# A change to a kernel

A Trainium2 kernel in Tile for eight cores. Each change is traced through the code before it is run; then its result is given, and at the end why.

## The inputs

From the reference program:

~~~python
kernel_name = 'mk_macaron_d1_jaxref_r8_3975e0'
_drawn_inputs = setup_float32
def setup_float32(seed: int=0):
    np.random.seed(seed)
    _w = jnp.asarray
    def _L0_attn_setup():
        import jax, jax.numpy as jnp
        import numpy as np
        HEADS = 16
        KV_HEADS = 4
        DIM_HEAD = 128
        DIM = 256
        ROPE_BASE = 10000.0
        def rotate_half(t):
            t1, t2 = jnp.split(t, 2, axis=-1)
            return jnp.concatenate((-t2, t1), axis=-1)
        def apply_rotary(t, cos, sin):
            return t * cos + rotate_half(t) * sin
        key = jax.random.key(0)
        ks = jax.random.split(key, 6)
        b, n = (4, 128)
        s = 1.0 / np.sqrt(DIM)
        x = jax.random.normal(ks[0], (b, n, DIM), dtype=jnp.float32)
        Wq = jax.random.normal(ks[1], (DIM, HEADS * DIM_HEAD), dtype=jnp.float32) * s
        Wk = jax.random.normal(ks[2], (DIM, KV_HEADS * DIM_HEAD), dtype=jnp.float32) * s
        Wv = jax.random.normal(ks[3], (DIM, KV_HEADS * DIM_HEAD), dtype=jnp.float32) * s
        Wo = jax.random.normal(ks[4], (HEADS * DIM_HEAD, DIM), dtype=jnp.float32) * s
        head_scale = 1.0 + 0.02 * jax.random.normal(ks[5], (1, HEADS, 1, 1), dtype=jnp.float32)
        return {'x': x, 'Wq': Wq, 'Wk': Wk, 'Wv': Wv, 'Wo': Wo, 'head_scale': head_scale}
    _L0_attn_in = _L0_attn_setup()
    def _L0_ffn_setup():
        import jax, jax.numpy as jnp
        import numpy as np
        D_MODEL = 256
        D_EXPERT = 1024
        EPS = 1e-08
        def ternary_quant(w):
            scale = jnp.mean(jnp.abs(w)) + EPS
            q = jnp.clip(jnp.round(w / scale), -1.0, 1.0) * scale
            return w + jax.lax.stop_gradient(q - w)
        key = jax.random.key(0)
        k_x, k_up, k_gate, k_down = jax.random.split(key, 4)
        std_in = 1.0 / np.sqrt(D_MODEL)
        std_exp = 1.0 / np.sqrt(D_EXPERT)
        return {'x': jax.random.normal(k_x, (4, 256, D_MODEL), dtype=jnp.float32), 'W_up': jax.random.normal(k_up, (D_EXPERT, D_MODEL), dtype=jnp.float32) * std_in, 'W_gate': jax.random.normal(k_gate, (D_EXPERT, D_MODEL), dtype=jnp.float32) * std_in, 'W_down': jax.random.normal(k_down, (D_MODEL, D_EXPERT), dtype=jnp.float32) * std_exp}
    _L0_ffn_in = _L0_ffn_setup()
    _d = {'L0_attn_x': _L0_attn_in['x'], 'L0_attn_Wq': _L0_attn_in['Wq'], 'L0_attn_Wk': _L0_attn_in['Wk'], 'L0_attn_Wv': _L0_attn_in['Wv'], 'L0_attn_Wo': _L0_attn_in['Wo'], 'L0_attn_head_scale': _L0_attn_in['head_scale'], 'L0_ffn_W_up': _L0_ffn_in['W_up'], 'L0_ffn_W_gate': _L0_ffn_in['W_gate'], 'L0_ffn_W_down': _L0_ffn_in['W_down']}
    _x0 = _d['L0_attn_x']
    _d['L0_attn_x'] = jax.random.normal(jax.random.fold_in(jax.random.key(0), 1), (16, 256, 256), dtype=_x0.dtype)
    del _x0
    return _d
def setup_float32(seed=0):
    import zlib
    import numpy as np
    out = dict(_drawn_inputs(seed))
    spreads = {}
    factors = {}
    for name, (base, spread) in spreads.items():
        noise = np.random.default_rng([zlib.crc32(name.encode()), seed]).standard_normal(out[name].shape)
        drawn = base * np.exp(spread * noise) if base else spread * noise
        out[name] = jnp.asarray(drawn.astype(out[name].dtype))
    for name, factor in factors.items():
        out[name] = (out[name] * factor).astype(out[name].dtype)
    return out
def setup_inputs():
    return {k: jnp.asarray(v).astype(jnp.bfloat16) for k, v in setup_float32(0).items()}
~~~

## The kernel

This version passes the check below.

~~~python
import contextlib
import numpy as np
import concourse.bass as bass
import concourse.tile as tile
from concourse import mybir
from concourse.libnrt import TRN2_NUM_CORES_PER_NODE as NODE
from concourse.libnrt import PhysicalAddress, get_dma_mask_from_physical, logical_to_physical_core_id
BF = mybir.dt.bfloat16
F32 = mybir.dt.float32
ALU = mybir.AluOpType
ACTF = mybir.ActivationFunctionType
AX = mybir.AxisListType
def input_shard_spec():
    return {"L0_attn_x": (("core_a", "core_b", "hbm"), None, None)}
def kernel(tc, ins, outs):
    nc = tc.nc
    x = ins["L0_attn_x"]
    out = outs[0]
    PE, ACT, DVE, POOL, SP = nc.tensor, nc.scalar, nc.vector, nc.gpsimd, nc.sync
    import ml_dtypes
    pos = np.arange(256, dtype=np.float32)
    inv = (1.0 / 10000.0 ** (np.arange(0, 128, 2, dtype=np.float32) / 128.0)).astype(np.float32)
    ang = pos[None, :] * np.concatenate([inv, inv])[:, None]
    cs_np = np.stack([np.cos(ang), np.sin(ang)], axis=1).astype(ml_dtypes.bfloat16)
    cs_d = nc.inline_tensor(np.ascontiguousarray(cs_np), name="rope_cs")
    with (
        tc.sbuf_pool(name="const", bufs=1) as cp,
        tc.sbuf_pool(name="work", bufs=3) as wp,
        tc.psum_pool(name="psum", bufs=8) as pp,
    ):
        def ps(shape=(128, 512), dt=F32):
            return pp.tile(list(shape), dt, tag="ps", name="ps")
        x_sb = cp.tile([128, 4, 256], BF, name="x_sb")
        wnat = [[cp.tile([128, 1024], BF, name=f"wnat{m}_{h}") for h in range(2)] for m in range(3)]
        wq = cp.tile([128, 2, 2048], BF, name="wq")
        wk = cp.tile([128, 2, 512], BF, name="wk")
        wkn = cp.tile([128, 2, 512], BF, name="wkn")
        wv = cp.tile([128, 2, 512], BF, name="wv")
        wo = cp.tile([128, 16, 256], BF, name="wo")
        hs = cp.tile([128, 16], BF, name="hs")
        cs = cp.tile([128, 2, 256], BF, name="cs")
        ident = cp.tile([128, 128], BF, name="ident_sb")
        xv = x.rearrange("b (t p) d -> p (b t) d", p=128)
        def load_w(eng, m, h):
            w = ins[("L0_ffn_W_up", "L0_ffn_W_gate", "L0_ffn_W_down")[m]]
            if m < 2:
                eng.dma_start(out=wnat[m][h][:].rearrange("p (t d) -> p t d", t=4),
                              in_=w[h * 512:(h + 1) * 512].rearrange("(t p) d -> p t d", p=128))
            else:
                eng.dma_start(out=wnat[m][h][:], in_=w[h * 128:(h + 1) * 128])
        SP.dma_start(out=x_sb[:, 0:2], in_=xv[:, 0:2])
        load_w(SP, 0, 0)
        load_w(ACT, 0, 1)
        SP.dma_start(out=x_sb[:, 2:4], in_=xv[:, 2:4])
        for m in (1, 2):
            for h in range(2):
                load_w(SP, m, h)
        SP.dma_start(out=cs[:], in_=cs_d[:, :, :])
        SP.dma_start(out=wkn[:], in_=ins["L0_attn_Wk"].rearrange("(t p) d -> p t d", p=128))
        SP.dma_start(out=wv[:], in_=ins["L0_attn_Wv"].rearrange("(t p) d -> p t d", p=128))
        for p in range(2):
            for k in range(2):
                for v in range(2):
                    SP.dma_start(out=wq[:, k, p * 1024:(p + 1) * 1024].rearrange("q (th s f) -> q th s f", th=8, s=2)[:, :, v, :],
                                 in_=ins["L0_attn_Wq"][k * 128:(k + 1) * 128, p * 1024 + v * 512:p * 1024 + (v + 1) * 512].rearrange("q (th f) -> q th f", th=8))
        SP.dma_start(out=hs[:], in_=ins["L0_attn_head_scale"].rearrange("a h b c -> a (h b c)").broadcast_to([128, 16]))
        SP.dma_start(out=wo[:], in_=ins["L0_attn_Wo"].rearrange("(t p) d -> p t d", p=128))
        POOL.memset(ident[:], 0.0)
        POOL.affine_select(out=ident[:], in_=ident[:], pattern=[[-1, 128]], compare_op=ALU.not_equal,
                           fill=1.0, base=0, channel_multiplier=1)
        nhalf = cp.tile([128, 4], F32, name="nhalf")
        POOL.memset(nhalf[:], -0.5)
        ones = cp.tile([128, 128], F32, name="ones")
        DVE.memset(ones[:], 1.0 / 262144.0)
        magic = cp.tile([128, 1], F32, name="magic")
        DVE.memset(magic[:], 192.0)
        one_col = cp.tile([128, 2], BF, name="one_col")
        DVE.memset(one_col[:], 1.0)
        tiny = cp.tile([128, 2], BF, name="tiny")
        DVE.memset(tiny[:], 0.0)
        warm = cp.tile([128, 512], BF, name="warm")
        DVE.memset(warm[:], 0.0)
        vaug = cp.tile([128, 4, 2, 2, 130], BF, name="vaug")
        POOL.memset(vaug[:, :, :, :, 128:130], 1.0)
        every = cp.tile([128, 4, 8, 256], BF, name="every")
        mine = cp.tile([128, 4, 256], BF, name="mine")
        scal = cp.tile([128, 3, 2], F32, name="scal")
        wT = [cp.tile([128, 2, 1024], BF, name="wuT"), cp.tile([128, 2, 1024], BF, name="wgT"),
              cp.tile([128, 8, 256], BF, name="wdT")]
        wacc = [cp.tile([128, 4], F32, name=f"wacc{m}") for m in range(3)]
        wraw = {}
        def w_abs(m, h, col, eng, lo=0, hi=1024):
            w = wnat[m][h][:, lo:hi]
            if eng is ACT:
                junk = wp.tile([128, 1024], BF, name="junk", tag="osb", bufs=3)
                ACT.activation(junk[:, lo:hi], w, ACTF.Abs, accum_out=wacc[m][:, col:col + 1])
            else:
                DVE.tensor_reduce(wacc[m][:, col:col + 1], w, AX.X, ALU.add, apply_absolute_value=True)
        def w_trans(m, h):
            pt = ps([128, 2, 512], BF)
            if m < 2:
                for e in range(4):
                    for k in range(2):
                        PE.transpose(pt[:, k, e * 128:(e + 1) * 128], wnat[m][h][:, e * 256 + k * 128:e * 256 + k * 128 + 128], ident[:])
            else:
                for e in range(8):
                    PE.transpose(pt[:].rearrange("p a b -> p (a b)")[:, e * 128:(e + 1) * 128],
                                 wnat[m][h][:, e * 128:(e + 1) * 128], ident[:])
            wraw[m, h] = pt
        wmask = {}
        def w_mask(m, h, eng):
            a = wmask[m, h] = wp.tile([128, 1024], BF, name="wmask", tag="pT0_1")
            if eng is POOL:
                POOL.scalar_tensor_tensor(a[:], wnat[m][h][:], -1.0, wnat[m][h][:], ALU.mult, ALU.max)
            else:
                DVE.tensor_scalar(a[:].bitcast(mybir.dt.uint16), wnat[m][h][:].bitcast(mybir.dt.uint16), 0x7FFF, None, ALU.bitwise_and)
        def w_sum(m):
            tot = ps([128, 1])
            for c in range(16):
                PE.matmul(tot[:], wmask[m, c // 8][:, (c % 8) * 128:(c % 8) * 128 + 128], one_col[:, 0:1], start=c == 0, stop=c == 15)
            DVE.tensor_copy(wacc[m][:, 0:1], tot[:])
        def w_scale(m, cols):
            tot = ps([128, 1])
            for c in range(cols):
                PE.matmul(tot[:], ones[:], wacc[m][:, c:c + 1], start=c == 0, stop=c == cols - 1)
            DVE.tensor_scalar(scal[:, m, 0:1], tot[:], 1e-8, None, ALU.add)
            DVE.reciprocal(scal[:, m, 1:2], scal[:, m, 0:1])
        wz = {}
        def w_round(m, h, eng, lo=0, hi=512):
            z = wz[m, h, lo] = wp.tile([128, 2, 512], BF, name="z", tag="pT0_0")
            if eng is ACT:
                ACT.activation(z[:, :, 0:hi - lo], wraw[m, h][:, :, lo:hi], ACTF.Identity, bias=magic[:], scale=scal[:, m, 1:2])
            else:
                DVE.tensor_scalar(z[:, :, 0:hi - lo], wraw[m, h][:, :, lo:hi], scal[:, m, 1:2], 192.0, ALU.mult, ALU.add)
        def w_clip(m, h, lo=0, hi=512):
            z = wz[m, h, lo]
            zc = z[:, :, 0:hi - lo]
            DVE.tensor_scalar(zc, zc, 192.0, 1.0, ALU.subtract, ALU.min)
            if m < 2:
                DVE.tensor_scalar(wT[m][:, :, h * 512 + lo:h * 512 + hi], zc, -1.0, None, ALU.max)
            else:
                DVE.tensor_scalar(wT[m][:, :, h * 128:(h + 1) * 128], z[:].rearrange("p a (b c) -> p (a b) c", c=128), -1.0, None, ALU.max)
        cfin = cp.tile([128, 1], F32, name="cfin")
        pow_inst = []
        def ln_s(src, t, st=None):
            if st is None:
                st = wp.tile([128, 2, 6], F32, name="st")
            else:
                st = st[0]
            DVE.bn_stats(st[:, t, :], src[:, t, :])
            if t == 0:
                mv = wp.tile([128, 2, 2], F32, name="mv")
                DVE.bn_aggr(mv[:, 0, :], st[:, 0, :])
                st = (st, mv)
            return st
        def ln_a(src, st=None):
            if st is None:
                st = ln_s(src, 0)
                ln_s(src, 1, st)
            st, mv = st
            DVE.bn_aggr(mv[:, 1, :], st[:, 1, :])
            ve = wp.tile([128, 2], F32, name="ve")
            DVE.tensor_scalar(ve[:], mv[:, :, 1], 1e-5, None, ALU.add)
            rs = wp.tile([128, 2], F32, name="rs")
            pow_inst.append(POOL.tensor_tensor(rs[:], ve[:], nhalf[:, 0:2], ALU.pow))
            return (src, mv, rs)
        def ln_b(s, xn=None):
            src, mv, rs = s
            if xn is None:
                xn = wp.tile([128, 2, 256], BF, name="xn")
            for t in range(2):
                DVE.tensor_scalar(xn[:, t, :], src[:, t, :], mv[:, t, 0:1], rs[:, t:t + 1], ALU.subtract, ALU.mult)
            return xn
        def ln_c(xn, xT=None, eng=None):
            pt = ps([128, 2, 2, 128], BF)
            for t in range(2):
                for k in range(2):
                    PE.transpose(pt[:, k, t, :], xn[:, t, k * 128:(k + 1) * 128], ident[:])
            if xT is None:
                xT = wp.tile([128, 2, 256], BF, name="xT")
            if eng is DVE:
                DVE.tensor_copy(xT[:], pt[:].rearrange("p k t c -> p k (t c)"))
            else:
                ACT.copy(xT[:], pt[:].rearrange("p k t c -> p k (t c)"))
            return xT
        def ffn_up(xT, g, sl):
            pu = ps()
            for e in range(2):
                et = g * 2 + e
                for k in range(2):
                    PE.matmul(pu[:, e * 256:(e + 1) * 256], wT[0][:, k, et * 128:(et + 1) * 128], xT[:, k, :], start=k == 0, stop=k == 1)
            ACT.activation(sl[:, g, :], pu[:], ACTF.Silu, scale=scal[:, 0, 0:1])
        def ffn_gate(xT, g, sl, hT, via_act=False):
            pg = ps()
            for e in range(2):
                et = g * 2 + e
                for k in range(2):
                    PE.matmul(pg[:, e * 256:(e + 1) * 256], wT[1][:, k, et * 128:(et + 1) * 128], xT[:, k, :], start=k == 0, stop=k == 1)
            src = pg
            if via_act:
                src = wp.tile([128, 512], BF, name="gt", bufs=2)
                ACT.copy(src[:], pg[:])
            DVE.tensor_tensor(hT[g][:].rearrange("p a b -> p (a b)"), src[:], sl[:, g, :], ALU.mult)
        def ffn_down(hT, res, dst, ts=(0, 1)):
            for t in ts:
                pd = ps([128, 256])
                for e in range(8):
                    PE.matmul(pd[:], hT[e // 2][:, e % 2, t * 128:(t + 1) * 128], wT[2][:, e, :], start=e == 0, stop=e == 7)
                DVE.scalar_tensor_tensor(dst[:, t, :], pd[:], cfin[:], res[:, t, :], ALU.mult, ALU.add)
        def new_sl():
            return wp.tile([128, 4, 512], BF, name="sl", bufs=2), [wp.tile([128, 2, 256], BF, name=f"hT{g}", bufs=2) for g in range(4)]
        x1a = cp.tile([128, 2, 2, 256], F32, name="x1a")
        x2a = cp.tile([128, 2, 2, 256], F32, name="x2a")
        x1 = [x1a[:, b] for b in range(2)]
        x2 = [x2a[:, b] for b in range(2)]
        xs = [x_sb[:, 2 * b:2 * b + 2, :] for b in range(2)]
        guard_engines = [mybir.EngineType.SP, mybir.EngineType.PE, mybir.EngineType.Activation, mybir.EngineType.DVE, mybir.EngineType.Pool]
        RLO, RHI = 1e-25, 1e25
        stack = contextlib.ExitStack()
        cc = stack.enter_context(tc.collective(replica_groups=[list(range(8))], shared_outs=[every[:]], sems=4))
        def scale_wo(h):
            for q in (4 * h, 4 * h + 2):
                POOL.tensor_tensor(wo[:, q:q + 2, :], wo[:, q:q + 2, :],
                                   hs[:, q:q + 2].unsqueeze(2).broadcast_to([128, 2, 256]), ALU.mult)
        ms_region = tc.manual_schedule(engines={mybir.EngineType.PE, mybir.EngineType.Activation,
                                                mybir.EngineType.DVE, mybir.EngineType.Pool})
        ms_region.__enter__()
        sl0, hT0 = new_sl()
        sl1, hT1 = new_sl()
        ACT.activation(tiny[:], tiny[:], ACTF.Silu)
        pwarm = ps()
        for _ in range(8):
            PE.matmul(pwarm[:], warm[:, 0:128], warm[:], start=True, stop=True)
        st0 = ln_s(xs[0], 0)
        ln_s(xs[0], 1, st0)
        l0 = ln_a(xs[0], st0)
        w_abs(0, 0, 0, DVE, 0, 512)
        w_abs(0, 0, 1, ACT, 512, 1024)
        w_trans(0, 0)
        xn0 = ln_b(l0)
        w_abs(0, 1, 2, ACT)
        w_trans(0, 1)
        st1 = ln_s(xs[1], 0)
        w_abs(1, 0, 0, ACT)
        xT0 = ln_c(xn0, eng=DVE)
        ln_s(xs[1], 1, st1)
        w_scale(0, 3)
        w_trans(1, 0)
        for _ in range(3):
            PE.matmul(pwarm[:], warm[:, 0:128], warm[:], start=True, stop=True)
        w_round(0, 0, DVE, 0, 256)
        w_round(0, 0, ACT, 256, 512)
        l1 = ln_a(xs[1], st1)
        w_clip(0, 0, 0, 256)
        w_round(0, 1, ACT, 0, 256)
        w_round(0, 1, ACT, 256, 512)
        w_abs(1, 1, 2, ACT, 512, 1024)
        ffn_up(xT0, 0, sl0)
        w_clip(0, 0, 256, 512)
        ffn_up(xT0, 1, sl0)
        w_clip(0, 1, 0, 256)
        w_trans(1, 1)
        xn1 = ln_b(l1)
        w_clip(0, 1, 256, 512)
        ffn_up(xT0, 2, sl0)
        xT1 = ln_c(xn1)
        w_abs(1, 1, 1, DVE, 0, 512)
        ffn_up(xT0, 3, sl0)
        w_scale(1, 3)
        w_round(1, 0, DVE)
        w_round(1, 1, ACT)
        ffn_up(xT1, 0, sl1)
        ffn_up(xT1, 1, sl1)
        w_clip(1, 0)
        w_mask(2, 0, DVE)
        w_mask(2, 1, DVE)
        ffn_up(xT1, 2, sl1)
        w_clip(1, 1)
        w_trans(2, 0)
        w_sum(2)
        w_trans(2, 1)
        w_scale(2, 1)
        w_round(2, 0, ACT)
        w_round(2, 1, ACT)
        ffn_up(xT1, 3, sl1)
        DVE.tensor_scalar(cfin[:], scal[:, 1, 0:1], scal[:, 2, 0:1], 0.5, ALU.mult, ALU.mult)
        ffn_gate(xT0, 0, sl0, hT0)
        w_clip(2, 0)
        ffn_gate(xT0, 1, sl0, hT0)
        ffn_gate(xT0, 2, sl0, hT0)
        w_clip(2, 1)
        ffn_gate(xT0, 3, sl0, hT0, True)
        ffn_gate(xT1, 0, sl1, hT1, True)
        for k in range(2):
            for p in range(2):
                for v in range(2):
                    POOL.tensor_copy(wk[:, k, p * 256:(p + 1) * 256].rearrange("q (h s f) -> q h s f", h=2, s=2)[:, :, v, :],
                                     wkn[:, k, p * 256 + v * 128:p * 256 + v * 128 + 128].rearrange("q (h f) -> q h f", h=2))
        scale_wo(0)
        scale_wo(1)
        ffn_down(hT0, xs[0], x1[0], (0,))
        st0 = ln_s(x1[0], 0)
        ffn_gate(xT1, 1, sl1, hT1, True)
        ffn_down(hT0, xs[0], x1[0], (1,))
        ln_s(x1[0], 1, st0)
        l0 = ln_a(x1[0], st0)
        ffn_gate(xT1, 2, sl1, hT1, True)
        ffn_gate(xT1, 3, sl1, hT1, True)
        xn0 = ln_b(l0)
        ffn_down(hT1, xs[1], x1[1], (0,))
        st1 = ln_s(x1[1], 0)
        ffn_down(hT1, xs[1], x1[1], (1,))
        ln_s(x1[1], 1, st1)
        l1 = ln_a(x1[1], st1)
        ms_region.__exit__(None, None, None)
        SC = 1.0 / float(np.sqrt(np.float32(128.0)))
        cosb = cs[:, 0, :].unsqueeze(1).broadcast_to([128, 4, 256])
        sinb = cs[:, 1, :].unsqueeze(1).broadcast_to([128, 4, 256])
        pT0, pT1 = {}, {}
        last_mask, last_exp = [], []
        kr = cp.tile([128, 4, 2, 256], BF, name="kr")
        qr = cp.tile([128, 4, 2, 4, 256], BF, name="qr")
        ri_all = cp.tile([128, 64], F32, name="ri_all")
        xT = [None, None]
        osb = {}
        oT = {}
        def k_proj(b):
            ks = wp.tile([128, 2, 2, 256], BF, name="ks", bufs=2)
            for p in range(2):
                pk = ps()
                for half in range(2):
                    for k in range(2):
                        PE.matmul(pk[:, half * 256:(half + 1) * 256], wk[:, k, (2 * p + half) * 128:(2 * p + half + 1) * 128],
                                  xT[b][:, k, :], start=k == 0, stop=k == 1)
                ACT.copy(ks[:, :, p, :], pk[:].rearrange("p (a i) -> p a i", a=2))
            return ks
        def k_rope(b, ks):
            f = lambda a: a.rearrange("p a n i -> p (a n) i")
            mc = wp.tile([128, 2, 2, 256], BF, name="kmc", bufs=2)
            ms = wp.tile([128, 2, 2, 256], BF, name="kms", bufs=2)
            DVE.tensor_tensor(f(mc[:]), f(ks[:]), cosb, ALU.mult)
            DVE.tensor_tensor(f(ms[:]), f(ks[:]), sinb, ALU.mult)
            DVE.tensor_tensor(kr[:, 2 * b:2 * b + 2, 0, :], mc[:, 0], ms[:, 1], ALU.subtract)
            DVE.tensor_tensor(kr[:, 2 * b:2 * b + 2, 1, :], mc[:, 1], ms[:, 0], ALU.add)
        def v_proj(b):
            for jt in range(2):
                pv = ps()
                for k in range(2):
                    PE.matmul(pv[:], xT[b][:, k, jt * 128:(jt + 1) * 128], wv[:, k, :], start=k == 0, stop=k == 1)
                ACT.copy(vaug[:, 2 * b:2 * b + 2, jt, :, 0:128], pv[:].rearrange("p (a v d) -> p a v d", a=2, v=2))
        def q_proj(b, p):
            qs = wp.tile([128, 2, 2, 2, 256], BF, name="qs", bufs=2)
            for g in range(2):
                for half in range(2):
                    pq = ps()
                    for t2 in range(2):
                        t = g * 2 + t2
                        for k in range(2):
                            qc = p * 1024 + (t * 2 + half) * 128
                            PE.matmul(pq[:, t2 * 256:(t2 + 1) * 256], wq[:, k, qc:qc + 128], xT[b][:, k, :], start=k == 0, stop=k == 1)
                    ACT.copy(qs[:, g, half].rearrange("p n i -> p (n i)"), pq[:])
            return qs
        def q_rope(b, p, qs):
            f = lambda a: a.rearrange("p a n i -> p (a n) i")
            qd = qr[:, 2 * b + p]
            mcs, mss = [], []
            for g in range(2):
                mcs.append(wp.tile([128, 2, 2, 256], BF, name=f"qmc{g}", bufs=2))
                mss.append(wp.tile([128, 2, 2, 256], BF, name=f"qms{g}", bufs=2))
            POOL.tensor_tensor(f(mss[1][:]), f(qs[:, 1]), sinb, ALU.mult)
            DVE.tensor_tensor(f(mcs[0][:]), f(qs[:, 0]), cosb, ALU.mult)
            DVE.tensor_tensor(f(mss[0][:]), f(qs[:, 0]), sinb, ALU.mult)
            DVE.tensor_tensor(qd[:, 0, 0:2], mcs[0][:, 0], mss[0][:, 1], ALU.subtract)
            DVE.tensor_tensor(qd[:, 1, 0:2], mcs[0][:, 1], mss[0][:, 0], ALU.add)
            DVE.tensor_tensor(f(mcs[1][:]), f(qs[:, 1]), cosb, ALU.mult)
            DVE.tensor_tensor(qd[:, 0, 2:4], mcs[1][:, 0], mss[1][:, 1], ALU.subtract)
            DVE.tensor_tensor(qd[:, 1, 2:4], mcs[1][:, 1], mss[1][:, 0], ALU.add)
        def scores(b, p):
            for s in range(2):
                pT0[b, p, s] = wp.tile([128, 4, 256], BF, name=f"pT0_{s}", tag=f"pT0_{s}")
                pT1[b, p, s] = wp.tile([128, 4, 128], BF, name=f"pT1_{s}")
            for piece in range(3):
                sc = [ps(), ps()]
                for half in range(2):
                    for s in range(2):
                        r = slice(64 * s, 64 * s + 64)
                        if piece < 2:
                            PE.matmul(sc[s][:].rearrange("p (n i) -> p n i", n=2), kr[r, 2 * b + p, half, 0:128],
                                      qr[r, 2 * b + p, half, 2 * piece:2 * piece + 2, :], start=half == 0, stop=half == 1)
                        else:
                            PE.matmul(sc[s][:].rearrange("p (n i) -> p n i", n=4), kr[r, 2 * b + p, half, 128:256],
                                      qr[r, 2 * b + p, half, :, 128:256], start=half == 0, stop=half == 1)
                for s in range(2):
                    if piece < 2:
                        n = 2
                        dst = pT0[b, p, s][:, 2 * piece:2 * piece + 2, :]
                        m = pT0[b, p, s][:, 2 * piece:2 * piece + 2, 0:128]
                    else:
                        n = 4
                        dst = m = pT1[b, p, s][:]
                    last_exp.append(ACT.activation(dst, sc[s][:].rearrange("p (n i) -> p n i", n=n), ACTF.Exp, scale=SC))
                    last_mask.append(POOL.affine_select(out=m, in_=m, pattern=[[0, n], [1, 128]], compare_op=ALU.is_ge,
                                                        fill=0.0, base=0, channel_multiplier=-1))
        def av(b, p, ss=(0, 1)):
            for s in ss:
                kv = 2 * p + s
                o = osb[b, kv] = wp.tile([128, 8, 128], BF, name="osb", tag="osb", bufs=3)
                for u0, n in ((0, 3), (3, 3), (6, 2)):
                    po = ps([128, 3, 129])
                    for j in range(n):
                        u = u0 + j
                        it, t = u // 4, u % 4
                        PE.matmul(po[:, j, :], pT0[b, p, s][:, t, it * 128:(it + 1) * 128], vaug[:, 2 * b + p, 0, s, 0:129], start=True, stop=it == 0)
                        if it == 1:
                            PE.matmul(po[:, j, :], pT1[b, p, s][:, t, :], vaug[:, 2 * b + p, 1, s, 0:129], start=False, stop=True)
                    ri = ri_all[:, (b * 4 + kv) * 8 + u0:(b * 4 + kv) * 8 + u0 + n]
                    DVE.reciprocal(ri, po[:, 0:n, 128])
                    DVE.tensor_tensor(o[:, u0:u0 + n, :], po[:, 0:n, 0:128],
                                      ri.unsqueeze(2).broadcast_to([128, n, 128]), ALU.mult)
        def o_trans(b, p, ss=(0, 1)):
            for s in ss:
                kv = 2 * p + s
                pt = ps([128, 8, 128], BF)
                for u in range(8):
                    PE.transpose(pt[:, u, :], osb[b, kv][:, u, :], ident[:])
                oT[b, kv] = wp.tile([128, 8, 128], BF, name="oT", bufs=8)
                ACT.copy(oT[b, kv][:], pt[:])
        def w_out(b, its=(0, 1)):
            for it in its:
                pw = ps([128, 256])
                for h in range(16):
                    PE.matmul(pw[:], oT[b, h // 4][:, it * 4 + h % 4, :], wo[:, h, :], start=h == 0, stop=h == 15)
                DVE.tensor_tensor(x2[b][:, it, :], x1[b][:, it, :], pw[:], ALU.add)
        def guard_a():
            m2 = cp.tile([128, 4], F32, name="m2")
            DVE.tensor_reduce(m2[:, 0:1], ri_all[:], AX.X, ALU.max)
            DVE.tensor_reduce(m2[:, 1:2], ri_all[:], AX.X, ALU.min)
            DVE.tensor_scalar(m2[:, 2:3], m2[:, 1:2], RLO, None, ALU.is_lt)
            DVE.scalar_tensor_tensor(m2[:, 3:4], m2[:, 0:1], RHI, m2[:, 2:3], ALU.is_gt, ALU.add)
            return m2
        def guard_b(m2):
            cnt = ps([1, 1])
            PE.matmul(cnt[:], m2[:, 3:4], ones[:, 0:1], start=True, stop=True)
            flag = cp.tile([1, 1], mybir.dt.int32, name="flag")
            DVE.tensor_scalar(flag[:], cnt[:], 0.0, None, ALU.is_gt)
            return flag
        def exact_attention():
            with tc.For_i(0, 2) as b:
                for it in range(2):
                    DVE.tensor_copy(x2a[:, bass.ds(b, 1), it, :], x1a[:, bass.ds(b, 1), it, :])
                with tc.For_i(0, 2) as p, tc.For_i(0, 4) as t:
                    bp = b * 2 + p
                    qe = wp.tile([128, 2, 256], BF, name="qe", bufs=1)
                    ke = wp.tile([128, 2, 256], BF, name="ke", bufs=1)
                    for half in range(2):
                        DVE.tensor_copy(qe[:, half, :], qr[:, bass.ds(bp, 1), half, bass.ds(t, 1), :])
                        DVE.tensor_copy(ke[:, half, :], kr[:, bass.ds(bp, 1), half, :])
                    for s in range(2):
                        r = slice(64 * s, 64 * s + 64)
                        for it in range(2):
                            w = (it + 1) * 128
                            sc = ps([128, 256])
                            for half in range(2):
                                PE.matmul(sc[:, 0:w], qe[r, half, it * 128:(it + 1) * 128],
                                          ke[r, half, 0:w], start=half == 0, stop=half == 1)
                            sf = wp.tile([128, 256], F32, name="sf", bufs=1)
                            DVE.tensor_scalar(sf[:, 0:w], sc[:, 0:w], SC, None, ALU.mult)
                            POOL.affine_select(out=sf[:, w - 128:w], in_=sf[:, w - 128:w], pattern=[[-1, 128]], compare_op=ALU.is_ge,
                                               fill=-3.4e38, base=0, channel_multiplier=1)
                            mx = wp.tile([128, 4], F32, name="mx", bufs=2)
                            DVE.tensor_reduce(mx[:, 0:1], sf[:, 0:w], AX.X, ALU.max)
                            DVE.tensor_scalar(mx[:, 1:2], mx[:, 0:1], -1.0, None, ALU.mult)
                            pe = wp.tile([128, 256], BF, name="pe", bufs=1)
                            ACT.activation(pe[:, 0:w], sf[:, 0:w], ACTF.Exp, bias=mx[:, 1:2], accum_out=mx[:, 2:3])
                            DVE.reciprocal(mx[:, 3:4], mx[:, 2:3])
                            DVE.tensor_scalar(pe[:, 0:w], pe[:, 0:w], mx[:, 3:4], None, ALU.mult)
                            pt = ps([128, 2, 128], BF)
                            for jt in range(it + 1):
                                PE.transpose(pt[:, jt, :], pe[:, jt * 128:(jt + 1) * 128], ident[:])
                            pq = wp.tile([128, 2, 128], BF, name="pq", bufs=1)
                            DVE.tensor_copy(pq[:, 0:it + 1], pt[:, 0:it + 1])
                            po = ps([128, 128])
                            for jt in range(it + 1):
                                PE.matmul(po[:], vaug[:, bass.ds(bp, 1), jt, s, 0:128], pq[:, jt, :], start=jt == 0, stop=jt == it)
                            ob = wp.tile([128, 128], BF, name="ob", bufs=1)
                            ACT.copy(ob[:], po[:])
                            pw = ps([128, 256])
                            PE.matmul(pw[:], ob[:], wo[:, bass.ds(p * 8 + t + 4 * s, 1), :], start=True, stop=True)
                            DVE.tensor_tensor(x2a[:, bass.ds(b, 1), it, :], x2a[:, bass.ds(b, 1), it, :], pw[:], ALU.add)
        xT[0] = ln_c(xn0)
        ks0 = k_proj(0)
        xn1 = ln_b(l1)
        v_proj(0)
        k_rope(0, ks0)
        q00 = q_proj(0, 0)
        xT[1] = ln_c(xn1)
        q_rope(0, 0, q00)
        q01 = q_proj(0, 1)
        ks1 = k_proj(1)
        q_rope(0, 1, q01)
        v_proj(1)
        scores(0, 0)
        k_rope(1, ks1)
        q10 = q_proj(1, 0)
        scores(0, 1)
        q_rope(1, 0, q10)
        av(0, 0)
        q11 = q_proj(1, 1)
        o_trans(0, 0)
        av(0, 1)
        scores(1, 0)
        q_rope(1, 1, q11)
        with tc.issue_after(last_mask[-1].ins):
            scale_wo(2)
        o_trans(0, 1)
        av(1, 0)
        with tc.issue_after(last_mask[-1].ins):
            scale_wo(3)
        scores(1, 1)
        ms_region = tc.manual_schedule(engines={mybir.EngineType.PE, mybir.EngineType.DVE, mybir.EngineType.Activation})
        ms_region.__enter__()
        with tc.issue_after(last_exp[-1].ins):
            ACT.activation(tiny[:], tiny[:], ACTF.Silu)
        o_trans(1, 0)
        w_out(0, (0,))
        st0 = ln_s(x2[0], 0)
        av(1, 1, (0,))
        av(1, 1, (1,))
        w_out(0, (1,))
        ln_s(x2[0], 1, st0)
        l0 = ln_a(x2[0], st0)
        o_trans(1, 1)
        xn0 = ln_b(l0)
        m2 = guard_a()
        w_out(1, (0,))
        st1 = ln_s(x2[1], 0)
        xT0 = ln_c(xn0)
        w_out(1, (1,))
        ln_s(x2[1], 1, st1)
        l1 = ln_a(x2[1], st1)
        flag = guard_b(m2)
        sl0, hT0 = new_sl()
        def up_gate0(g, xT0):
            ffn_up(xT0, g, sl0)
            ffn_gate(xT0, g, sl0, hT0)
        for g in range(2):
            up_gate0(g, xT0)
        unsafe = nc.values_load(flag[:], engines=guard_engines)
        xn1 = ln_b(l1)
        for g in range(2, 4):
            up_gate0(g, xT0)
        ffn_down(hT0, x2[0], mine[:, 0:2, :], (0,))
        xT1 = ln_c(xn1)
        ffn_down(hT0, x2[0], mine[:, 0:2, :], (1,))
        with tc.If(unsafe, preferred_fallthrough_block=True):
            exact_attention()
            ln_c(ln_b(ln_a(x2[0])), xT0)
            for g in range(4):
                up_gate0(g, xT0)
            ffn_down(hT0, x2[0], mine[:, 0:2, :])
            ln_c(ln_b(ln_a(x2[1])), xT1)
        ms_region.__exit__(None, None, None)
        sl1, hT1 = new_sl()
        for g in range(4):
            ffn_up(xT1, g, sl1)
            ffn_gate(xT1, g, sl1, hT1)
        ffn_down(hT1, x2[1], mine[:, 2:4, :])
        plan = {}
        for par in range(2):
            phys = [logical_to_physical_core_id(lg, par, trn_type="TRN2") for lg in range(NODE)]
            for lg in range(NODE):
                plan[par, phys[lg]] = (lg % 8, phys[lg - lg % 8])
        def popcount(m):
            return bin(m).count("1")
        ov = out.rearrange("(r b) (t p) d -> b t p r d", r=8, t=2)
        for i in range(4):
            ACT.dma_start(out=ov[i // 2, i % 2][:, 0, :], in_=mine[:, i, :])
        if True:
            for arm in tc.SwitchCoreId([mybir.EngineType.Pool, mybir.EngineType.SP], n=2 * NODE):
                par = arm.node_id_4 & 1
                rank, root = plan[par, arm.pa.phys]
                if rank != 0:
                    pa = PhysicalAddress.from_phys(root)
                    mask = get_dma_mask_from_physical(arm.pa.phys, root)
                    for i in range(4):
                        cc.remote_dma(every[:, i, rank, :], mine[:, i, :], remote_sem=cc.sems[i],
                                      pid=pa.pnc, routing_id=pa.rid, dma_engine_mask=mask)
                else:
                    cc.wait_entry_barrier(synchronizes=[])
                    first = [k for k, v in plan.items() if k[0] == par and v[1] == arm.pa.phys and v[0] != 0]
                    inc = sum(popcount(get_dma_mask_from_physical(ph, root)) for _, ph in first)
                    for i in range(4):
                        cc.wait_inc(cc.sems[i], inc, acquire=[every[:, i]])
                        SP.dma_start(out=ov[i // 2, i % 2][:, 1:8, :], in_=every[:, i, 1:8, :])
        stack.close()
~~~

## The check

Each version is built for the chip and then run in the instruction-level simulator with its race detector on. The run must end, and the outputs must be finite and agree with the reference within bounds. A version can fail by a data race, a semaphore race, a deadlock, NaN or inf, wrong values, a read of memory that it has not written, or a refusal by the build. The simulator fills memory that was never written with NaN and refuses most reads of bytes that still belong to an earlier tile. Tile gives a tile its slot at its first write; tiles of one tag take their slots in the order in which the code first writes them, while other ready work may be reordered; a deadlock over slots is found when the kernel is built. The race detector takes semaphore waits and drains, with what follows from them, as order. Queue order serves between TensorE's matmuls and transposes, except in the row-tile case below; on another engine it does not order a compute instruction's write after an earlier compute instruction's read, whatever the distance. It also counts as data races, when nothing orders them, two engines on one PSUM bank and 32-partition quadrant, reads included; two matmuls from different row tiles of one tiling mode into one bank and quadrant; and two Pool instructions in which different Q7 cores both read or both write the same 16 partitions, the cores being counted from each operand's start partition. A wait on an engine's compute instruction covers its earlier compute instructions. Most reads of SBUF or PSUM bytes last written under another tensor's name are refused, padding included.

## Change 1, to the kernel above

~~~diff
--- before.py
+++ after.py
@@ -72,6 +72,8 @@
         POOL.memset(nhalf[:], -0.5)
         ones = cp.tile([128, 128], F32, name="ones")
         DVE.memset(ones[:], 1.0 / 262144.0)
+        epsc = cp.tile([128, 1], F32, name="epsc")
+        DVE.memset(epsc[:], 1e-8 * 2048.0)
         magic = cp.tile([128, 1], F32, name="magic")
         DVE.memset(magic[:], 192.0)
         one_col = cp.tile([128, 2], BF, name="one_col")
@@ -111,7 +113,7 @@
         def w_mask(m, h, eng):
             a = wmask[m, h] = wp.tile([128, 1024], BF, name="wmask", tag="pT0_1")
             if eng is POOL:
-                POOL.scalar_tensor_tensor(a[:], wnat[m][h][:], -1.0, wnat[m][h][:], ALU.mult, ALU.max)
+                POOL.tensor_scalar(a[:].bitcast(mybir.dt.uint16), wnat[m][h][:].bitcast(mybir.dt.uint16), 0x7FFF, None, ALU.bitwise_and)
             else:
                 DVE.tensor_scalar(a[:].bitcast(mybir.dt.uint16), wnat[m][h][:].bitcast(mybir.dt.uint16), 0x7FFF, None, ALU.bitwise_and)
         def w_sum(m):
@@ -121,10 +123,11 @@
             DVE.tensor_copy(wacc[m][:, 0:1], tot[:])
         def w_scale(m, cols):
             tot = ps([128, 1])
+            PE.matmul(tot[:], ones[:], epsc[:], start=True, stop=False)
             for c in range(cols):
-                PE.matmul(tot[:], ones[:], wacc[m][:, c:c + 1], start=c == 0, stop=c == cols - 1)
-            DVE.tensor_scalar(scal[:, m, 0:1], tot[:], 1e-8, None, ALU.add)
-            DVE.reciprocal(scal[:, m, 1:2], scal[:, m, 0:1])
+                PE.matmul(tot[:], ones[:], wacc[m][:, c:c + 1], start=False, stop=c == cols - 1)
+            DVE.reciprocal(scal[:, m, 1:2], tot[:])
+            DVE.tensor_copy(scal[:, m, 0:1], tot[:])
         wz = {}
         def w_round(m, h, eng, lo=0, hi=512):
             z = wz[m, h, lo] = wp.tile([128, 2, 512], BF, name="z", tag="pT0_0")
@@ -235,10 +238,10 @@
         ln_s(xs[0], 1, st0)
         l0 = ln_a(xs[0], st0)
         w_abs(0, 0, 0, DVE, 0, 512)
+        w_abs(0, 1, 2, ACT)
         w_abs(0, 0, 1, ACT, 512, 1024)
         w_trans(0, 0)
         xn0 = ln_b(l0)
-        w_abs(0, 1, 2, ACT)
         w_trans(0, 1)
         st1 = ln_s(xs[1], 0)
         w_abs(1, 0, 0, ACT)
@@ -251,6 +254,8 @@
         w_round(0, 0, DVE, 0, 256)
         w_round(0, 0, ACT, 256, 512)
         l1 = ln_a(xs[1], st1)
+        w_mask(2, 0, POOL)
+        w_mask(2, 1, POOL)
         w_clip(0, 0, 0, 256)
         w_round(0, 1, ACT, 0, 256)
         w_round(0, 1, ACT, 256, 512)
@@ -272,8 +277,6 @@
         ffn_up(xT1, 0, sl1)
         ffn_up(xT1, 1, sl1)
         w_clip(1, 0)
-        w_mask(2, 0, DVE)
-        w_mask(2, 1, DVE)
         ffn_up(xT1, 2, sl1)
         w_clip(1, 1)
         w_trans(2, 0)
~~~

### Trace

1. The hunks in the diff's order.
   - (a) New const tile `epsc` `[128,1]` F32, with a DVE memset.
   - (b) The POOL branch of `w_mask` becomes a uint16 `tensor_scalar` with `ALU.bitwise_and`.
   - (c) `w_scale` gains an opening matmul on `epsc`. Its other matmuls take `start=False`, the `1e-8` add goes, `reciprocal` reads PSUM, and a copy fills `scal[:, m, 0:1]`.
   - (d) `w_abs(0, 1, 2, ACT)` moves ahead of `w_abs(0, 0, 1, ACT, 512, 1024)` (tag `osb`).
   - (e) Two POOL `w_mask` calls appear after `l1 = ln_a(xs[1], st1)` (tag `pT0_1`).
   - (f) The two DVE `w_mask` calls go.

2. Hunk (a), who writes `epsc` and does it fit? `DVE.memset(epsc[:], 1e-8 * 2048.0)` writes all 128 partitions under that name, before the manual region. The only reader is the new matmul, so it is never read unwritten.
   - Const bytes per partition, rounded to 32: x_sb 2048, wnat 12288, wq 8192, wk/wkn/wv 6144, wo 8192, cs 1024, ident 256, ones 512, warm 1024, vaug 4160, every 16384, mine 2048, wT 12288, x1a/x2a 8192, kr 4096, qr 16384, ri_all 256. The small tiles with `epsc` add 416. Total: 103904.
   - Work bytes: osb 6144, pT0_0 and pT0_1 12288, pT1 6144, the LN smalls 480, xn and xT 6144, gt 2048, sl 8192, hT 8192, ks 4096, kmc/kms 8192, qs 8192, qmc/qms 16384, oT 16384, the guard path's tiles 4416. Total: 107296.
   - Together 211200, against about 208 KiB. The growth is 32 bytes and about 1,600 stay free, so the space holds.

3. Hunk (c), is the epsilon right? `ones` holds 1/262144 and `epsc` holds 2.048e-5. Each output row receives 128 × 2.048e-5 / 262144 = 1e-8, the constant that was removed. Both operands are F32 and the shapes are `[128,128]` by `[128,1]`, like the `wacc` matmuls beside it.

4. Hunk (c), do the accumulate flags hold together?
   - For `w_scale(0, 3)` the flags run: `epsc` start=True, stop=False; c=0 False/False; c=1 False/False; c=2 False/True.
   - For `w_scale(2, 1)`: `epsc` True/False; c=0 False/True.
   - The Trainium skill's PSUM page says that the first matmul clears the written bits over its bank and quadrants, and that a later one without the flag accumulates where the bit is set. The first writes column 0 on all four quadrants, so the rest add.
   - `tot` is a `ps` tile in its own bank, and the region keeps PE in code order, so no other group opens there. The value is sum + 1e-8.

5. Hunk (c), the reads. `DVE.reciprocal(scal[:, m, 1:2], tot[:])` and `DVE.tensor_copy(scal[:, m, 0:1], tot[:])` each have a single PSUM input and an fp32 SBUF output, which VectorE may do. Both follow the last matmul by a tracked dependence on `tot`. Does a reader of `scal[:, m, 0:1]` come too early now that it is written second? `ffn_up` reads `scal[:, 0, 0:1]` after `w_scale(0, 3)`. `cfin` reads columns for m=1 and m=2 after `w_scale(2, 1)`. `w_round` reads column 1. Each reader stands later in the code and gets its semaphore, so the swap is harmless.

6. Hunk (d), could the new ACT order stall? `w_abs(0, 1, 2, ACT)` needs `wnat[0][1]`, loaded from ACT's queue before the region; the other call needs `wnat[0][0]`, loaded from SP. Neither load waits on the region. Four `junk` tiles are first written on ACT in order through three `osb` slots, and the fourth only needs an earlier ACT instruction finished. Columns 2 and 1 of `wacc[0]` are separate, and `w_scale(0, 3)` still follows all three writers. No cycle forms.

7. Hunks (e) and (f), slots and order. The two masks are the first users of `pT0_1`, with three buffers, so both get free slots. On Pool they stand after the second `pow` and before the `wk` copies. Their only wait is the DMA of `wnat[2][0]` and `wnat[2][1]`, which SP issues without waiting on Pool. `w_sum(2)` reads `wmask[2, c // 8]`: c=0 reads columns 0:128 of tile 0, c=7 columns 896:1024, c=15 the same of tile 1. All are written under the `wmask` name, as the bitcast does not change the tensor. The third `pT0_1` user is in `scores`; reuse after it waits on `w_sum`'s PE reads. Thus there is no deadlock and no untracked overwrite.

8. Hunk (e), Pool against Pool. Both masks start at partition 0, as do the neighbouring `pow` and the `wk` copies. Each Q7 core keeps its own 16 partitions and the two outputs are different tiles, so no cross-core clash arises. Input and output are in SBUF, which satisfies the ban on PSUM.

9. Hunk (b), is the operation itself legal on Pool? The line is `POOL.tensor_scalar(a[:].bitcast(mybir.dt.uint16), wnat[m][h][:].bitcast(mybir.dt.uint16), 0x7FFF, None, ALU.bitwise_and)`. The arithmetic intent is sound: 0x7FFF clears a bf16 sign bit, provided the lane carries raw bits and the immediate is a raw pattern. The Trainium skill's page on DVE scalar operands and raw-bit mode describes that behaviour, with uint16 zero-extended and immediates raw, for the Vector engine only. For GpSimd the skill names an exact 32-bit integer add as a special native case and says that the ordinary elementwise path computes in fp32. It does not say that Pool has a bitwise form.

10. Does any passing line close that doubt? Pool otherwise runs `memset`, `affine_select`, `tensor_copy` and `tensor_tensor` with `mult` and `pow`; none is bitwise. The removed Pool body computed the absolute value as `-1.0` times the input, then `ALU.max`, while the DVE branch beside it already used the mask. The printed code therefore gives no Pool precedent for `bitwise_and`. It is a new operation and engine pairing, reached twice, and a refusal would come at build time on every schedule.

11. Weighing. The epsilon fold, the flags, the reordering, the slots and the 32 bytes all close. What remains open is the uint16 `bitwise_and` on Pool, for which neither the code nor the Trainium skill gives support. If it were accepted and the bits treated as raw, the result would equal the DVE form and the version would pass. The forecast leans to the build refusing the Pool bitwise instruction, with a pass as the main alternative.

Verdict before the run: the build refuses it (chance of passing: 40 in 100).

### Result

The version was refused by the build.

~~~text
AssertionError: tensor_scalar on nc.gpsimd: op0=bitwise_and and op1=bypass must each be one of bypass, add, subtract, mult, max, min, is_equal, is_gt, is_ge, is_le, is_lt, the Pool engine's TENSOR_SCALAR op set (neuron-cc: NCC_IXCG966 "Instruction engine check failed (Pool)"; a bit-vector op pair is a Vector-engine-only form there, NCC_IBIR766). not_equal and the bit-vector ops run on nc.vector.tensor_scalar; divide, pow, mod and abs_max on neither engine's tensor_scalar
~~~

## Trying a fix

Step 9 found this fault: the message refuses `tensor_scalar on nc.gpsimd` because `op0=bitwise_and` is outside Pool's TENSOR_SCALAR set (NCC_IXCG966). The repair can form the absolute value on Pool arithmetically; `mult` is in that set, and `max` against the source can follow.

~~~diff
--- before.py
+++ after.py
@@ -114,5 +114,6 @@
             a = wmask[m, h] = wp.tile([128, 1024], BF, name="wmask", tag="pT0_1")
             if eng is POOL:
-                POOL.tensor_scalar(a[:].bitcast(mybir.dt.uint16), wnat[m][h][:].bitcast(mybir.dt.uint16), 0x7FFF, None, ALU.bitwise_and)
+                POOL.tensor_scalar(a[:], wnat[m][h][:], -1.0, None, ALU.mult)
+                POOL.tensor_tensor(a[:], a[:], wnat[m][h][:], ALU.max)
             else:
                 DVE.tensor_scalar(a[:].bitcast(mybir.dt.uint16), wnat[m][h][:].bitcast(mybir.dt.uint16), 0x7FFF, None, ALU.bitwise_and)
~~~

`mult` is in the list that the message prints, and negating bf16 is exact, so the maximum with the source is the same magnitude as the mask gave. Both instructions keep the partitions, and Tile orders the second after the first. The new risk is `ALU.max` in a Pool `tensor_tensor`, which no printed line uses; the list covers only `tensor_scalar`. No tile is added, so about 1,600 bytes stay free. A pass is likely. Chance of passing: 84 in 100.

The patched version was refused by the build.

~~~text
AssertionError: tensor_tensor on nc.gpsimd: max with in0 dt.bfloat16, in1 dt.bfloat16 and out dt.bfloat16 has no Pool-engine datapath: with a floating-point out the Pool engine runs only pow, or add, subtract and mult on floating-point inputs (neuron-cc: NCC_IBIR766 "the Pool engine only supports pow/add/subtract/mult for float TensorTensor", or NCC_IXCG966 / NCC_IXCG083 when in0 is a 32- or 64-bit integer); use nc.vector.tensor_tensor
~~~

### A second try, on top of the first

The run shows that the first cause was right and the patch fell short: the `bitwise_and` refusal is gone, but the second patched line is now refused. `POOL.tensor_tensor(a[:], a[:], wnat[m][h][:], ALU.max)` has bf16 inputs and output, and the message allows Pool's floating-point `tensor_tensor` only `pow`, `add`, `subtract` and `mult`. Maximum against a constant stays open, since the first message lists `max` and `mult` for `tensor_scalar`. The repair can therefore put the maximum in the scalar form and join the two tensors by a permitted operation. Doubling max(w, 0) and subtracting w does this: a positive w gives 2w - w = w, a negative one gives 0 - w = -w. Taking max(w, 0) - min(w, 0) would need a second tile, and a full one of 2048 bytes exceeds the about 1,600 free.

~~~diff
--- before.py
+++ after.py
@@ -114,6 +114,6 @@
             a = wmask[m, h] = wp.tile([128, 1024], BF, name="wmask", tag="pT0_1")
             if eng is POOL:
-                POOL.tensor_scalar(a[:], wnat[m][h][:], -1.0, None, ALU.mult)
-                POOL.tensor_tensor(a[:], a[:], wnat[m][h][:], ALU.max)
+                POOL.tensor_scalar(a[:], wnat[m][h][:], 0.0, 2.0, ALU.max, ALU.mult)
+                POOL.tensor_tensor(a[:], a[:], wnat[m][h][:], ALU.subtract)
             else:
                 DVE.tensor_scalar(a[:].bitcast(mybir.dt.uint16), wnat[m][h][:].bitcast(mybir.dt.uint16), 0x7FFF, None, ALU.bitwise_and)
~~~

Both operations of the `tensor_scalar` are in its printed list, and `subtract` is in the list for a floating-point `tensor_tensor`. Doubling a bf16 weight is exact and so is the subtraction, so `w_sum(2)` adds the same magnitudes. No tile is added, the partitions match, and the write in place resembles `scale_wo`. What remains is a fault elsewhere that the build refusals hid, such as in the reordered `w_scale`; the trace found none there. Chance of passing: 91 in 100.

The patched version passed the check.

The run confirms that both Pool instructions build and that `w_sum(2)` stays right; `w_scale` and the moved `w_abs` passed with them, not alone, and nothing was run on a chip. The patch cures the fault, giving up the one-instruction mask for two. "exceeds the about 1,600 free" holds only for newly allocated space: `pT0_1` has a third buffer. The DVE branch's `bitwise_and` would mend it too, giving up the move to Pool.

## Why change 1 failed

Which operations Pool accepts depends on the instruction form, and both rules come from the build's messages. `tensor_scalar` there takes add, subtract, mult, minimum, maximum and some compares, while bit-vector operations belong to the Vector engine. The skill page on raw-bit mode describes AND for the Vector engine and does not contradict this. A `tensor_tensor` with a floating-point output has another set, with `pow` but without maximum. In the passing kernel both calls passed `DVE`, so the Pool branch was not emitted there.

On a chip. The build refuses this version, so no program exists and nothing reaches a chip.

The trace in hindsight. Steps 9 and 10 decided it: they isolated the new operation on Pool and held. The space total recounts to 211200 bytes of about 208 KiB, and the patched version adds no tile to it. The forecast of a refusal rested on missing support rather than on a known operation set, which the messages now supply. The first try then met the same kind of gap in another form: a maximum that one Pool instruction accepts is refused in the other. The patched version keeps the `epsc` matmul, the reciprocal from PSUM, the moved `w_abs` and the masks on Pool.

To carry over. When an operation moves from the Vector engine to Pool, check it against Pool's set for that very instruction form: `tensor_scalar` there takes subtract, min and max but no bit-vector op such as `bitwise_and`, and a floating-point `tensor_tensor` takes pow, add, subtract and mult but not max. Check also whether the Pool branch was ever called before.
